# A change to a kernel

A Trainium2 kernel in Tile. Each change is traced through the code before it is run; then its result is given, and at the end why.

## The inputs

From the reference program:

~~~python
kernel_name = 'mk_adaln_d2_jaxref_r8_28c836'
~~~

The reference program's inputs, by name, type and shape:

~~~text
L0_attn_x: float32 [8, 256, 128]
L0_attn_w_qkv: float32 [384, 128]
L0_attn_w_gated: float32 [128, 128]
L0_attn_w_proj: float32 [128, 128]
L0_attn_gn_weight: float32 [128]
L0_attn_gn_bias: float32 [128]
L0_ffn_Wg: float32 [128, 8]
L0_ffn_W1: float32 [8, 128, 512]
L0_ffn_b1: float32 [8, 512]
L0_ffn_W2: float32 [8, 512, 128]
L0_ffn_b2: float32 [8, 128]
L0_c: float32 [8, 128]
L0_wmod: float32 [128, 768]
L1_attn_Wq: float32 [128, 128]
L1_attn_Wk: float32 [128, 128]
L1_attn_Wv: float32 [128, 128]
L1_attn_Wo: float32 [128, 128]
L1_ffn_router_w: float32 [8, 128]
L1_ffn_router_b: float32 [8]
L1_ffn_gate_w: float32 [8, 512, 128]
L1_ffn_up_w: float32 [8, 512, 128]
L1_ffn_down_w: float32 [8, 128, 512]
L1_c: float32 [8, 128]
L1_wmod: float32 [128, 768]
~~~

## The kernel

This version passes the check below. Parts that the changes do not touch are left out, as marked.

~~~python
from contextlib import ExitStack
import numpy as np
import concourse.bass as bass
import concourse.tile as tile
from concourse import mybir
from concourse.masks import make_causal_mask, make_identity
from concourse._compat import with_exitstack
FP = mybir.dt.float32
BF = mybir.dt.bfloat16
I32 = mybir.dt.int32
U32 = mybir.dt.uint32
AF = mybir.ActivationFunctionType
ALU = mybir.AluOpType
AX = mybir.AxisListType
P = 128
B, T, C = 8, 256, 128
NH, HD = 16, 8
NE, FF = 8, 512
NFC = FF // P
G = 4
GT = B * T // G
NTL = GT // P
HG = 2
HT = HG * NTL
NB = (2 * G * NTL * P + NE * (P - 1)) // P
EARLY = -(-(2 * HT * P - NE * (P - 1)) // P)
NS = (2 * HT * P + NE * (P - 1)) // P
LATE = NB - EARLY
CHUNKS = [(j, min(j + 3, EARLY)) for j in range(0, EARLY, 3)]
# ... lines 30 to 33 left out
AHEAD = 16
# ... lines 35 to 48 left out
def kernel_body(
# ... lines 50 to 59 left out
    l1_w: bass.AP,
    l1_wr: bass.AP,
    l1_br: bass.AP,
    l1_ew: bass.AP,
    l1_c: bass.AP,
    l1_wmod: bass.AP,
    rope: bass.AP,
    headcols: bass.AP,
    headdiag: bass.AP,
    headpairs: bass.AP,
    out: bass.AP,
):
    nc = tc.nc
    const = ctx.enter_context(tc.tile_pool(name="const", bufs=1))
    ew = ctx.enter_context(tc.tile_pool(name="ew", bufs=6))
    wk = ctx.enter_context(tc.tile_pool(name="wk", bufs=2))
    sm = ctx.enter_context(tc.tile_pool(name="sm", bufs=3))
    ps = ctx.enter_context(tc.tile_pool(name="ps", bufs=2, space=bass.MemoryType.PSUM))
    def load(name, src, tag=None):
        t = const.tile(list(src.shape), FP, tag=tag or name, name=name)
# ... lines 80 to 82 left out
    x_view = x_in.rearrange("(g t p) c -> g p t c", p=P, t=NTL)
    out_view = out.rearrange("(g t p) c -> g p t c", p=P, t=NTL)
    xg.append(load("x0", x_view[0]))
    c0_sb = load("c0", l0_c)
    wmod0_sb = load("wmod0", l0_wmod, "wmod")
    w0_sb = load("w0", l0_w)
    rope_sb = load("rope", rope)
    for g in range(1, G):
        xg.append(load(f"x{g}", x_view[g]))
    cols_sb = load("cols", headcols)
    diag_sb = load("diag", headdiag)
    pairs_sb = load("pairs", headpairs)
    gn_sb = load("gn", l0_gn)
    wg_sb = load("wg", l0_wg)
    b2_sb = load("b2", l0_b2)
    c1_sb = load("c1", l1_c)
    wmod1_sb = load("wmod1", l1_wmod, "wmod")
    w1a_sb = load("w1a", l1_w)
    wr_sb = load("wr", l1_wr)
    br_sb = const.tile([P, NE], FP, tag="br", name="br_sb")
# ... lines 103 to 108 stand in the diff
    nc.vector.tensor_copy(ident16, ident)
    cmask = const.tile([P, P], BF, tag="cmask", name="cmask")
    make_causal_mask(nc, cmask, mask_val=-1e30)
    tri = const.tile([P, P], FP, tag="tri", name="tri")
    nc.gpsimd.memset(tri, 1.0)
    nc.gpsimd.affine_select(
        out=tri, in_=tri, compare_op=ALU.is_ge, fill=0.0, base=0,
        pattern=[[1, P]], channel_multiplier=-1,
    )
    mhalf = const.tile([P, NTL], FP, tag="mhalf", name="mhalf")
    nc.gpsimd.memset(mhalf, -0.5)
    iota = const.tile([P, NE], FP, tag="iota", name="iota")
    nc.gpsimd.iota(iota, pattern=[[1, NE]], base=0, channel_multiplier=0,
                   allow_small_or_imprecise_dtypes=True)
    before16 = const.tile([P, P], BF, tag="before16", name="before16")
    upto = const.tile([P, NE, NE], FP, tag="upto", name="upto")
    marks = const.tile([P, 2, NE, HT], FP, tag="marks", name="marks")
    row16 = const.tile([P, P], BF, tag="row16", name="row16")
    block = const.tile([P, NB], FP, tag="block", name="block")
    token_row = const.tile([P, 1], FP, tag="token_row", name="token_row")
# ... lines 129 to 134 stand in the diff
        vtiles.append(vzt)
        vz.append(vzt[:, : 4 * P].rearrange("p (j c) -> p j c", j=4))
        vd.append(
            vzt.rearrange("p (j x) -> p j x", x=P + HD)[:, :, :P]
            .rearrange("p j (i m) -> p j i m", i=4)[:, :, :, :HD]
        )
    ones16 = const.tile([P, P], BF, tag="ones16", name="ones16")
    zmax, tag_no = [], [0]
    for u in range(2):
        zmax.append(const.tile([P, 4, 4, 32], BF, tag=f"zmax{u}", name=f"zmax{u}"))
    def bank(tag, name):
        return ps.tile([P, 512], FP, tag=tag, name=name, bufs=NSC if tag == "sc" else 8 - NSC)
    sides = []
    def tick():
        for side in list(sides):
            if next(side, True):
                sides.remove(side)
    def hop(step):
        for _ in range(PACE.get(step, 1)):
            yield
    def ticks(step):
        for _ in range(PACE.get(step, 1)):
            tick()
    def settle():
        while sides:
            tick()
    def blanks():
# ... lines 162 to 166 left out
        nc.gpsimd.affine_select(
            out=before16, in_=before16, compare_op=ALU.is_gt, fill=0.0, base=0,
            pattern=[[1, P]], channel_multiplier=-1,
        )
        nc.gpsimd.memset(upto, 1.0)
        nc.gpsimd.affine_select(
            out=upto, in_=upto, compare_op=ALU.is_ge, fill=0.0, base=0,
            pattern=[[1, NE], [-1, NE]], channel_multiplier=0,
        )
        for half in range(2):
            nc.gpsimd.iota(marks[:, half], pattern=[[0, NE], [P, HT]], base=P - 1 + half,
                           channel_multiplier=0, allow_small_or_imprecise_dtypes=True)
        nc.gpsimd.iota(row16, pattern=[[1, P]], base=0, channel_multiplier=0,
                       allow_small_or_imprecise_dtypes=True)
        nc.gpsimd.iota(block, pattern=[[1, NB]], base=0, channel_multiplier=0,
                       allow_small_or_imprecise_dtypes=True)
# ... lines 183 to 191 stand in the diff
            nc.gpsimd.memset(z, 0.0)
    made = {}
    def modulation(layer, c_sb, wmod_sb):
        sc = const.tile([P, B], FP, tag=f"sc{layer}", name=f"sc{layer}")
        nc.scalar.activation(sc, c_sb, AF.Silu)
        yield from hop("mod.silu")
        pm = bank("sc", f"pmod{layer}")
        pmv = pm[:, : 4 * B].rearrange("p (s b) -> p s b", s=4)
        for s in range(4):
            nc.tensor.matmul(pmv[:, s, :], lhsT=wmod_sb[:, s, :], rhs=sc, start=True, stop=True)
        mod = const.tile([P, 4, B], FP, tag=f"mod{layer}", name=f"mod{layer}")
# ... lines 203 to 205 left out
        gates = const.tile([P, B, 2, P], FP, tag=f"gates{layer}", name=f"gates{layer}")
        rows = const.tile([P, B, 2, P], FP, tag="rows", name=f"rows{layer}")
        made[layer] = (mod, gates, rows)
        for b in range(0, B, 2):
            yield from hop("mod.next")
            if b % 4 == 0:
                scb = wk.tile([P, 4, P], FP, tag="hm", name=f"scb{layer}_{b}")
                nc.vector.tensor_copy(scb, sc[:, b : b + 4].unsqueeze(2).to_broadcast([P, 4, P]))
                yield from hop("mod.scb")
            pg = bank("sc", f"pg{layer}_{b}")
# ... lines 216 to 223 left out
            nc.scalar.activation(size, pg, AF.Abs, scale=2.0)
            nc.vector.scalar_tensor_tensor(
                gates[:, b : b + 2].rearrange("p b s c -> p (b s c)"),
                size, 0.5, sign, ALU.max, ALU.mult,
            )
            yield from hop("mod.rows")
            pr = bank("sc", f"pr{layer}_{b}")
# ... lines 231 to 236 left out
            nc.scalar.copy(rows[:, b : b + 2, 0, :], prv[:, :, 0, :])
            nc.scalar.activation(rows[:, b : b + 2, 1, :], prv[:, :, 1, :], AF.Identity, bias=1.0)
    def transposed(key, tiles):
        pt = bank("sc", f"pt_{key}")
        for t, src in enumerate(tiles):
            nc.tensor.transpose(pt[:, t * P : (t + 1) * P], src, ident)
        return pt
    def inv_std(key, var, n):
        ve = sm.tile([P, n], FP, tag=f"ve{n}", name=f"ve_{key}")
        nc.vector.tensor_scalar(ve, var, EPS, None, ALU.add)
        rstd = sm.tile([P, n], FP, tag=f"rstd{n}", name=f"rstd_{key}")
# ... lines 248 to 262 stand in the diff
                nc.vector.tensor_scalar(
                    xn[:, t, :], xg[g][:, t, :], mv[:, t, 0:1], rstd[:, t : t + 1],
                    ALU.subtract, ALU.mult,
# ... lines 266 to 277 stand in the diff
        for n in range(2):
            b = 2 * g + n
            nc.scalar.activation(
                hT[:, n * T : (n + 1) * T], pt[:, n * T : (n + 1) * T], AF.Identity,
# ... lines 282 to 288 stand in the diff
        return p
    def by_token(name, hT, w):
        p = bank("sc", name)
        pv = p.rearrange("p (t c) -> p t c", t=NTL)
        for t in range(NTL):
            nc.tensor.matmul(
                pv[:, t, :], lhsT=hT[:, t * P : (t + 1) * P], rhs=w, start=True, stop=True
            )
        return pv
    def add_gated(key, g, gates, which, y, tmp=None, add=nc.gpsimd):
        if tmp is None:
            tmp = wk.tile([P, NTL, P], FP, tag="t3", name=f"res_{key}", bufs=1)
        for n in range(2):
            gt = gates[:, 2 * g + n, which, :].unsqueeze(1).to_broadcast([P, 2, P])
            nc.vector.tensor_tensor(
                tmp[:, 2 * n : 2 * n + 2, :], y[:, 2 * n : 2 * n + 2, :], gt, ALU.mult
            )
        add.tensor_tensor(xg[g], xg[g], tmp, ALU.add)
    def masked(name, src):
        nc.gpsimd.affine_select(
            out=src, in_=src, compare_op=ALU.is_ge, fill=0.0, base=0,
            pattern=[[0, 4], [1, P]], channel_multiplier=-1,
        )
    def placed(name, tag, src):
        z = wk.tile([P, 4, T], FP, tag=tag, name=name)
        for j in range(4):
            col = cols_sb[:, 0, j : j + 1]
            if j % 2 == 0:
                nc.scalar.activation(z[:, j, :], src, AF.Copy, scale=col)
            else:
                nc.gpsimd.tensor_scalar(z[:, j, :], src, col, 1.0, ALU.mult, ALU.mult)
# ... lines 320 to 323 left out
    routed, halfway = {}, {}
    def route(layer, half, ready, wr, bias):
        key = f"r{layer}_{half}"
        sh = [P, HT, NE]
        both = sm.tile([P, HT + 1, NE], BF, tag="both", name=f"both_{key}", bufs=2)
        nc.gpsimd.memset(both[:, HT, :], 0.0)
        lg = sm.tile(sh, FP, tag="lg", name=f"lg_{key}", bufs=2)
        mx = sm.tile(sh, FP, tag="mx", name=f"mx_{key}", bufs=2)
        mi = sm.tile(sh, U32, tag="mi", name=f"mi_{key}", bufs=2)
        for u in range(HG):
            g = HG * half + u
            while g not in ready:
                yield
            tiles = slice(u * NTL, (u + 1) * NTL)
            got = []
            hm = wk.tile([P, NTL, P], FP, tag="hm", name=f"hm_{key}_{u}")
            yield from modulated_norm(f"{key}_{u}", g, layer, SB, CB, got, hm)
            (hT,) = got
            p = bank("sc", f"plg_{key}_{u}")
            pv = p[:, : NTL * NE].rearrange("p (t e) -> p t e", t=NTL)
            for t in range(NTL):
# ... lines 345 to 351 stand in the diff
            if bias is None:
                nc.vector.tensor_copy(lg[:, tiles, :], pv)
            else:
                nc.vector.tensor_tensor(
                    lg[:, tiles, :], pv, bias.unsqueeze(1).to_broadcast([P, NTL, NE]), ALU.add
                )
# ... lines 358 to 364 stand in the diff
        for k in range(2):
            nc.vector.tensor_tensor(
                pick[:, k], iota.unsqueeze(1).to_broadcast(sh),
                at[:, k, :].unsqueeze(2).to_broadcast(sh), ALU.is_equal,
            )
        nc.vector.tensor_tensor(both[:, :HT, :], pick[:, 0], pick[:, 1], ALU.add)
# ... lines 371 to 377 stand in the diff
        for t in range(HT):
            nc.tensor.matmul(
                pc[:, t + 1 :, :], lhsT=ones16,
# ... lines 381 to 391 stand in the diff
            base2 = sm.tile([P, NE], FP, tag="base2", name=f"base2_{key}", bufs=1)
            past = sm.tile([P, 3, NE], FP, tag="past", name=f"past_{key}", bufs=1)
            known = sm.tile([P, NS], FP, tag="known", name=f"known_{key}", bufs=1)
            halfway[layer] = (left, base2, past, known)
        else:
# ... lines 397 to 403 stand in the diff
            nc.vector.tensor_tensor(total, count, left, ALU.add)
            count = total
        nc.vector.tensor_tensor(
            big, count.unsqueeze(2).to_broadcast([P, NE, HT]), marks[:, half], ALU.is_gt
        )
        need = sm.tile([P, NE], FP, tag="need", name=f"need_{key}", bufs=2)
        nc.vector.tensor_reduce(need, big, AX.X, ALU.add)
        nc.vector.tensor_tensor(big, upto, need.unsqueeze(1).to_broadcast([P, NE, NE]), ALU.mult)
        ends = sm.tile([P, NE], FP, tag="ends", name=f"ends_{key}", bufs=2)
        nc.vector.tensor_reduce(ends, big, AX.X, ALU.add)
# ... lines 414 to 420 stand in the diff
            all_full = ends[:, NE - 1 : NE]
            nc.vector.tensor_tensor(step, iota, ends, ALU.subtract)
            nc.vector.tensor_scalar(step, step, all_full, float(P), ALU.add, ALU.mult)
            nc.vector.scalar_tensor_tensor(
                over, need.unsqueeze(1).to_broadcast(sh), float(P), pos[:, :HT, :],
                ALU.mult, ALU.is_le,
            )
            nc.vector.tensor_tensor(
                over, over, step.unsqueeze(1).to_broadcast(sh), ALU.mult
            )
            nc.vector.scalar_tensor_tensor(
                at_slot, first.unsqueeze(1).to_broadcast(sh), float(P), pos[:, :HT, :],
                ALU.mult, ALU.add,
            )
        else:
            nc.vector.tensor_tensor(step, first, iota, ALU.subtract)
            nc.vector.tensor_scalar(step, step, float(NE - 1), float(P), ALU.add, ALU.mult)
            nc.vector.tensor_tensor(
                over, pos[:, :HT, :], left.unsqueeze(1).to_broadcast(sh), ALU.add
            )
            nc.vector.scalar_tensor_tensor(
                over, over, float(P), step.unsqueeze(1).to_broadcast(sh), ALU.is_ge, ALU.mult
            )
            nc.vector.tensor_tensor(
                at_slot, pos[:, :HT, :], base2.unsqueeze(1).to_broadcast(sh), ALU.add
            )
        nc.vector.tensor_tensor(at_slot, at_slot, over, ALU.add)
        mine = wk.tile([P, 2, HT, NE], FP, tag="mine", name=f"mine_{key}", bufs=1)
        nc.vector.tensor_tensor(
            mine, pick, at_slot.unsqueeze(1).to_broadcast([P, 2, HT, NE]), ALU.mult
        )
        slot_f = sm.tile([P, 2, HT], FP, tag="slf", name=f"slf_{key}", bufs=2)
        nc.vector.tensor_reduce(slot_f, mine, AX.X, ALU.add)
        slot = sm.tile([P, 2, HT], I32, tag="slot", name=f"slot_{key}")
        nc.vector.tensor_copy(slot, slot_f)
        row = sm.tile([P, 2, HT], I32, tag="row", name=f"row_{key}", bufs=2)
        nc.vector.tensor_tensor(row, slot, low_bits, ALU.bitwise_and)
        part = sm.tile([P, 2, 2, HT], FP, tag="part", name=f"part_{key}")
# ... lines 459 to 465 stand in the diff
        if half == 0:
            nc.vector.tensor_scalar(behind[:, 0, :], ends, token_row[:, 0:1], None, ALU.is_le)
            nc.vector.tensor_reduce(ex_f, behind[:, 0, :], AX.X, ALU.add)
            nc.vector.tensor_copy(ex, ex_f)
        else:
            nc.vector.tensor_tensor(past[:, 2, :], past[:, 2, :], ends, ALU.add)
            nc.vector.tensor_scalar(behind, past, token_row[:, 0:1], None, ALU.is_le)
# ... lines 473 to 479 stand in the diff
        )[..., :n_blocks]
        nc.vector.tensor_tensor(
            owner[:, 1],
            block[:, lo : lo + n_blocks].unsqueeze(1).unsqueeze(1).to_broadcast(per),
            part[:, 0].unsqueeze(3).to_broadcast(per), ALU.is_equal,
        )
        nc.vector.tensor_scalar(owner[:, 0], owner[:, 1], token_row[:, 0:1], None, ALU.mult)
# ... lines 487 to 493 stand in the diff
                for k in range(2):
                    hot = sm.tile([P, P], BF, tag="hot", name=f"hot_{key}_{k}_{t}", bufs=4)
                    nc.vector.tensor_scalar(
                        hot, row16, part[:, 1, k, t : t + 1], None, ALU.is_equal
                    )
                    hots.append(hot)
            if t == 2:
                pown = bank("sc", f"pown_{key}")[:, : 2 * n_blocks].rearrange(
                    "p (i j) -> p i j", i=2
                )
            if t >= 2:
                for k in range(2):
                    nc.tensor.matmul(
                        pown, lhsT=hots[2 * (t - 2) + k], rhs=owner[:, :, k, t - 2, :],
# ... lines 508 to 522 stand in the diff
            nc.vector.tensor_copy(past[:, 0, :], ends)
            nc.vector.tensor_scalar(past[:, 1, :], iota, all_full, 1.0, ALU.add, ALU.add)
# ... lines 525 to 539 stand in the diff
        j = gathered.get(layer, 0)
        q = CHUNK_OF[j]
        t = j - CHUNKS[q][0]
        if t == 0:
            raw[layer, q] = wk.tile(
                [P, NTL, P], FP, tag="xr", name=f"xr_{layer}_{q}", bufs=AHEAD // NTL
            )
        half = int(j >= EARLY)
        token = routed[layer, half][4]
        col = j - half * EARLY
        gathered[layer] = j + 1
        nc.gpsimd.indirect_dma_start(
            out=raw[layer, q][:, t, :], out_offset=None,
            in_=xs[: HT * P, :] if half == 0 else xs[:, :],
# ... lines 554 to 564 stand in the diff
            a, b = CHUNKS[q]
            while gathered[layer] < b:
                if known_rows(layer, gathered[layer]):
                    gather(layer)
                else:
                    tick()
            n = b - a
            key = f"{layer}_{q}"
            xr = raw[layer, q]
            pt = transposed(f"s{key}", [xr[:, t, :] for t in range(n)])
            xT = wk.tile([P, NTL, P], FP, tag="t2", name=f"xT_{key}")
            nc.scalar.copy(xT[:, :n, :].rearrange("p t c -> p (t c)"), pt[:, : n * P])
            return xT
        full = []
        def matrices(j):
            ex = routed[layer, int(j >= EARLY)][3]
            src = blob[bass.ds(
                nc.sync.value_load(ex[j : j + 1, 0:1], min_val=0, max_val=NE - 1), 1
# ... lines 583 to 588 left out
            wd = wk.tile([P, FF], FP, tag="a", name=f"wd_{layer}_{j}", bufs=8)
            nc.sync.dma_start(out=wd, in_=src[:, 2 * FF :])
            return we, wd
        def leave(j, w2, h, yr):
            py = bank("sc", f"py_{layer}_{j}")[:, :P]
            for fc in range(NFC):
                nc.tensor.matmul(
                    py, lhsT=h[:, fc, :], rhs=w2[:, fc * C : (fc + 1) * C],
                    start=(fc == 0), stop=(fc == NFC - 1),
# ... lines 598 to 651 stand in the diff
            if at < HT:
                if t == 0:
                    accs.append(wk.tile([P, NTL, P], FP, tag="y0", name=f"acc_{key}_{u}"))
                yk = wk.tile([P, 2, P], FP, tag="yk", name=f"yk_{key}_{at}", bufs=4)
                yks[at] = yk
                for k in range(2):
                    nc.gpsimd.indirect_dma_start(
                        out=yk[:, k, :], out_offset=None,
                        in_=ys[: NS * P, :] if half == 0 else ys[:, :],
                        in_offset=bass.IndirectOffsetOnAxis(
                            ap=slot[:, k, at : at + 1], axis=0
# ... lines 663 to 672 stand in the diff
                            pw[:NE, j * P : (j + 1) * P], gw[:, 0, u * NTL + j, :], ident
                        )
                    gwT = wk.tile([P, GT], FP, tag="t3", name=f"gwT_{key}_{u}", bufs=1)[:NE, :]
                    nc.scalar.copy(gwT, pw[:NE, :])
                yk, acc = yks[at - 2], accs[u]
# ... lines 678 to 684 stand in the diff
                acc[:, t, :], yk[:, 1, :], w[:, 1, at - 2 : at - 1], acc[:, t, :],
                ALU.mult, ALU.add,
            )
# ... lines 688 to 700 stand in the diff
        t1 = wk.tile([P, 2, T], FP, tag="t1", name=f"{name}_1")
        t2 = wk.tile([P, 2, T], FP, tag="t2", name=f"{name}_2")
        for dst, wt, i in ((t1, w, tab), (t2, ws, tab + 1)):
            p = by_channel(f"p{name}{i}", wt, hT).rearrange("p (b t) -> p b t", b=2)
            nc.vector.tensor_tensor(
                dst, p, rope_sb[:, i, :].unsqueeze(1).to_broadcast([P, 2, T]), ALU.mult
            )
        r = wk.tile([P, GT], FP, tag=name[0] + "r", name=name)
        nc.gpsimd.tensor_tensor(r.rearrange("p (b t) -> p b t", b=2), t1, t2, ALU.add)
        return r
    def retention(groups, finished):
        grp, row = {}, {}
        rows = [(g, n) for g in groups for n in range(2)]
        def project(g):
# ... lines 715 to 717 left out
            (hT,) = got
            qr = rotated(f"q{key}", WQ, WQS, hT, 0)
            yield from hop("a0.q")
            kr = rotated(f"k{key}", WK, WKS, hT, 2)
            yield from hop("a0.k")
            v = wk.tile([P, NTL, P], FP, tag="v0", name=f"v_{key}")
            nc.scalar.copy(v, by_token(f"pv_{key}", hT, WV))
            y = wk.tile([P, 2, T], FP, tag="y0", name=f"y_{key}")
            S = wk.tile([P, 2, P], FP, tag="S", name=f"S_{key}")
            grp[g] = (hT, qr, kr, v, S, y)
            yield from hop("a0.v")
            pk = bank("sc", f"pk_{key}")
# ... lines 730 to 734 left out
            pS = bank("sc", f"pS_{key}")
# ... lines 736 to 740 left out
            nc.vector.tensor_tensor(
                S, pS[:, : 2 * P].rearrange("p (b c) -> p b c", b=2),
                diag_sb[:, 0, :].unsqueeze(1).to_broadcast([P, 2, P]), ALU.mult,
            )
        def place(at):
# ... lines 746 to 749 left out
        def scores(at, c):
# ... lines 751 to 754 left out
            for i in range(4):
                part = slice(32 * i, 32 * i + 32)
                sc = bank("sc", f"rs_{g}_{n}_{c}_{i}").rearrange("p (j t) -> p j t", j=4)
                nc.tensor.matmul(
                    sc, lhsT=kr[part, t0 : t0 + P], rhs=z[part, :, c * P : (c + 1) * P],
# ... lines 760 to 773 left out
        def sums(at, c, as_):
# ... lines 775 to 783 left out
            for j in range(4):
                for i in range(4):
                    part = slice(32 * i, 32 * i + 32)
# ... lines 787 to 794 left out
        def normed(g, n):
            yield from hop("n.begin")
            key = f"a0_{g}"
            hT, y = grp[g][0], grp[g][5]
# ... lines 799 to 826 left out
            rstd = inv_std(f"gn{key}", pq[:, 0:2], 2)
# ... lines 828 to 845 left out
        for step, _ in enumerate(project(groups[0])):
# ... lines 847 to 849 left out
        for at, (g, n) in enumerate(rows):
# ... lines 851 to 868 left out
        for half in range(2):
# ... lines 870 to 884 left out
    class Attention:
# ... lines 886 to 933 left out
        def maxima(self, at, c, k):
            g, n = self.rows[at]
            row = self.row[at]
# ... lines 937 to 939 left out
            for i in range(4):
                sc = bank("sc", f"sm_{tag}_{i}").rearrange("p (j s) -> p j s", j=4)
                if k == c:
                    nc.tensor.matmul(
                        sc, lhsT=ident16, rhs=cmask.unsqueeze(1).to_broadcast([P, 4, P]),
# ... lines 945 to 948 left out
            for i in range(4):
                part = slice(32 * i, 32 * i + 32)
# ... lines 951 to 975 left out
                pt = ps.tile([P, 4, P], BF, tag="sc", name=f"pz_{g}_{n}_{c}", bufs=NSC)
# ... lines 977 to 984 left out
        def weights(self, at, c, k):
# ... lines 986 to 989 left out
            for i in range(4):
                part = slice(32 * i, 32 * i + 32)
                sc = bank("sc", f"se_{tag}_{i}").rearrange("p (j t) -> p j t", j=4)
# ... lines 993 to 995 left out
            for i in range(4):
                part = slice(32 * i, 32 * i + 32)
# ... lines 998 to 1008 left out
        def sums(self, at, c, k, es):
            g, n = self.rows[at]
            row = self.row[at]
# ... lines 1012 to 1067 left out
        def run(self):
            last = None
            rows = self.rows
            for at in range(len(rows)):
# ... lines 1072 to 1074 left out
                for r, (c, k) in enumerate(ROUNDS):
# ... lines 1076 to 1081 left out
                    ticks("att.maxima")
# ... lines 1083 to 1085 left out
                    if r == 0 and prep < len(rows):
                        self.place_k(prep)
                    if r == 1 and nxt < len(rows):
                        self.place_q(nxt)
                    ticks("att.sums")
            self.sums(*last)
    def hidden1(tag, we, xT):
        pg = bank("sc", f"pg_{tag}").rearrange("p (f t) -> p f t", f=NFC)
        pu = bank("sc", f"pu_{tag}").rearrange("p (f t) -> p f t", f=NFC)
        for i, p in enumerate((pg, pu)):
            for fc in range(NFC):
# ... lines 1097 to 1100 left out
        sg = wk.tile([P, NFC, P], FP, tag="t1", name=f"sg_{tag}")
        nc.scalar.activation(sg, pg, AF.Silu)
        h = wk.tile([P, NFC, P], FP, tag="hs", name=f"h_{tag}", bufs=3)
        nc.vector.tensor_tensor(h, pu, sg, ALU.mult)
        return h
    with tc.manual_schedule():
        sides.append(modulation(0, c0_sb, wmod0_sb))
        sides.append(blanks())
        kept, mixed, attended = set(), set(), set()
        def routing(half, *rest):
            yield from route(rest[0], half, *rest[1:])
            if half == 0:
                yield from begun(rest[0])
        for half in range(2):
            sides.append(routing(half, 0, kept, wg_sb, None))
        retention(range(G), kept.add)
        while 0 not in begin:
            tick()
        def later_modulation():
            while (0, 1) not in routed:
                yield
            yield from modulation(1, c1_sb, wmod1_sb)
# ... lines 1123 to 1133 stand in the diff
        while 1 not in begin:
# ... lines 1135 to 1142 stand in the diff
    p = np.arange(P)
    head, dim = p // HD, p % HD
    half = (dim // 2 * 2).astype(f)
    t = np.arange(T, dtype=f)
    inv_freq = (f(1.0) / f(10000.0) ** (half / f(HD))).astype(f)
    angle = (inv_freq[:, None] * t[None, :]).astype(np.float64)
    cos, sin = np.cos(angle), np.sin(angle)
    base = ((half + f(0.4) * f(HD)) / f(1.4 * HD)).astype(np.float64)
    power = (np.arange(T) - T // 2) / 512.0
    scale = base[:, None] ** power[None, :]
# ... lines 1153 to 1155 left out
    fq = scale * decay
    fk = HD**-0.5 / (scale * decay)
    rope = np.stack([cos * fq, sign * sin * fq, cos * fk, sign * sin * fk], axis=1).astype(f)
    place = (head[:, None] % 4 == np.arange(4)[None, :]).astype(np.float64)
    cols = np.stack([place, place * HD**-0.5], axis=1).astype(f)
    same = (head[:, None] == head[None, :]).astype(np.float64)
    diag = np.stack([same, same / HD], axis=1).astype(f)
    pairs = np.zeros((P, 2, 2, P))
    for c in range(P):
        at = 32 * (c // 32) + 16 * (c // HD % 2)
# ... lines 1166 to 1168 left out
def _laid_out(i):
    a = {k: np.asarray(v) for k, v in i.items()}
    pairs = np.arange(C) ^ 1
    wq, wk, wv = np.split(a["L0_attn_w_qkv"], 3, axis=0)
    l0_w = [wq.T, wq[pairs].T, wk.T, wk[pairs].T, wv.T, a["L0_attn_w_gated"].T, a["L0_attn_w_proj"].T]
    l1_w = [a[f"L1_attn_{n}"].T for n in ("Wq", "Wk", "Wv", "Wo")]
    def mods(w):
        return w.reshape(C, 6, C)[:, list(MOD_ORDER), :]
    return {
        "x_in": a["L0_attn_x"].reshape(B * T, C),
        "l0_w": np.stack(l0_w, axis=1),
        "l0_gn": np.stack([a["L0_attn_gn_weight"], a["L0_attn_gn_bias"]], axis=1),
        "l0_wg": a["L0_ffn_Wg"],
        "l0_ew": np.concatenate(
# ... lines 1183 to 1187 left out
            axis=2,
# ... lines 1189 to 1195 left out
        "l1_ew": np.concatenate(
# ... lines 1197 to 1201 left out
            axis=2,
# ... lines 1203 to 1207 left out
def kernel(**inputs):
# ... lines 1209 to 1212 left out
    for name, a in _laid_out(inputs).items():
        a = np.ascontiguousarray(a)
        arrays[f"in_{name}_dram"] = a
        args.append(
            nc.dram_tensor(
# ... lines 1218 to 1220 left out
    args.append(nc.dram_tensor("out_0_dram", (B * T, C), FP, kind="ExternalOutput").ap())
# ... lines 1222 to 1225 left out
~~~

## The check

Each version is built for the chip and then run in the instruction-level simulator with its race detector on. The run must end, and the outputs must be finite and agree with the reference within bounds. A version can fail by a data race, a semaphore race, a deadlock, NaN or inf, wrong values, a read of memory that it has not written, or a refusal by the build. The simulator fills memory that was never written with NaN and refuses most reads of bytes that still belong to an earlier tile. Tile gives a tile its slot at its first write; tiles of one tag take their slots in the order in which the code first writes them, while other ready work may be reordered; a deadlock over slots is found when the kernel is built.

## Change 1, to the kernel above

~~~diff
--- before.py
+++ after.py
@@ -103,6 +103,7 @@
     nc.sync.dma_start(out=br_sb, in_=l1_br.partition_broadcast(P))
     xs = tc.dram_tile([G * GT, C], FP, name="xs")
     ys = tc.dram_tile([NB * P, C], FP, name="ys")
+    yt = tc.dram_tile([NB * P + 2 * G * GT, C], FP, name="yt")
     ident = const.tile([P, P], FP, tag="ident", name="ident")
     make_identity(nc, ident)
     ident16 = const.tile([P, P], BF, tag="ident16", name="ident16")
@@ -129,6 +130,8 @@
     token_tile = const.tile([P, 2, 2, HT], FP, tag="token_tile", name="token_tile")
     low_bits = const.tile([P, 2, HT], I32, tag="low_bits", name="low_bits")
     seven = const.tile([P, 1], I32, tag="seven", name="seven")
+    slot_no = const.tile([P, NB], FP, tag="slot_no", name="slot_no")
+    token_bits = const.tile([P, LATE], I32, tag="token_bits", name="token_bits")
     vz, vd, vtiles = [], [], []
     for t in range(NTL):
         vzt = const.tile([P, 4 * (P + HD)], FP, tag=f"vz{t}", name=f"vz{t}")
@@ -183,9 +186,13 @@
         nc.gpsimd.iota(token_row, pattern=[[0, 1]], base=0, channel_multiplier=1,
                        allow_small_or_imprecise_dtypes=True)
         for half in range(2):
-            nc.gpsimd.iota(token_tile[:, half], pattern=[[0, 2], [1, HT]], base=half * HT,
-                           channel_multiplier=0, allow_small_or_imprecise_dtypes=True)
+            nc.gpsimd.iota(token_tile[:, half], pattern=[[2 * HT, 2], [1, HT]],
+                           base=NB + half * HT, channel_multiplier=0,
+                           allow_small_or_imprecise_dtypes=True)
         nc.gpsimd.iota(low_bits, pattern=[[0, 2], [0, HT]], base=P - 1, channel_multiplier=0)
+        nc.gpsimd.iota(slot_no, pattern=[[P, NB]], base=0, channel_multiplier=1,
+                       allow_small_or_imprecise_dtypes=True)
+        nc.gpsimd.iota(token_bits, pattern=[[0, LATE]], base=2 * HT * P - 1, channel_multiplier=0)
         nc.gpsimd.iota(seven, pattern=[[0, 1]], base=NE - 1, channel_multiplier=0)
         yield from hop("blanks")
         for z in zmax:
@@ -248,15 +255,16 @@
         nc.gpsimd.tensor_tensor(rstd, ve, mhalf[:, :n], ALU.pow)
         return rstd
     def modulated_norm(key, g, layer, shift, scale, got, hm=None):
+        part = key[: 4 if key[0] == "r" else 2]
         st = sm.tile([P, NTL, 6], FP, tag="lnst", name=f"lnst_{key}", bufs=2)
         mv = sm.tile([P, NTL, 2], FP, tag="lnmv", name=f"lnmv_{key}")
         for t in range(NTL):
             nc.vector.bn_stats(st[:, t, :], xg[g][:, t, :])
-        yield from hop(f"{key[:2]}.stats")
+        yield from hop(f"{part}.stats")
         for t in range(NTL):
             nc.vector.bn_aggr(mv[:, t, :], st[:, t, :])
         rstd = inv_std(key, mv[:, :, 1], NTL)
-        yield from hop(f"{key[:2]}.rstd")
+        yield from hop(f"{part}.rstd")
         xn = wk.tile([P, NTL, P], FP, tag="xn", name=f"xn_{key}")
         for n in range(2):
             for t in (2 * n, 2 * n + 1):
@@ -266,12 +274,12 @@
                 )
             if hm is not None:
                 b, rows = 2 * g + n, made[layer][2]
-                part = hm[:, 2 * n : 2 * n + 2, :]
+                rows_n = hm[:, 2 * n : 2 * n + 2, :]
                 sc, sh = (rows[:, b, i, :].unsqueeze(1).to_broadcast([P, 2, P]) for i in (1, 0))
-                nc.gpsimd.tensor_tensor(part, xn[:, 2 * n : 2 * n + 2, :], sc, ALU.mult)
-                nc.gpsimd.tensor_tensor(part, part, sh, ALU.add)
-            yield from hop(f"{key[:2]}.xn")
-        yield from hop(f"{key[:2]}.turn")
+                nc.gpsimd.tensor_tensor(rows_n, xn[:, 2 * n : 2 * n + 2, :], sc, ALU.mult)
+                nc.gpsimd.tensor_tensor(rows_n, rows_n, sh, ALU.add)
+            yield from hop(f"{part}.xn")
+        yield from hop(f"{part}.turn")
         pt = transposed(key, [xn[:, t, :] for t in range(NTL)])
         hT = wk.tile([P, GT], FP, tag="hT", name=f"hT_{key}", bufs=3)
         mod = made[layer][0]
@@ -282,7 +290,7 @@
                 bias=mod[:, shift, b : b + 1], scale=mod[:, scale, b : b + 1],
             )
         got.append(hT)
-        yield from hop(f"{key[:2]}.hT")
+        yield from hop(f"{part}.hT")
     def by_channel(name, w, hT):
         p = bank("sc", name)
         nc.tensor.matmul(p, lhsT=w, rhs=hT, start=True, stop=True)
@@ -345,7 +353,7 @@
                 nc.tensor.matmul(
                     pv[:, t, :], lhsT=hT[:, t * P : (t + 1) * P], rhs=wr, start=True, stop=True
                 )
-            yield from hop(f"r{layer}.logits")
+            yield from hop(f"{key}.logits")
             nc.scalar.dma_start(
                 out=xs.rearrange("(g t p) c -> g p t c", p=P, t=NTL)[g], in_=hm
             )
@@ -358,7 +366,7 @@
             for t in range(u * NTL, (u + 1) * NTL):
                 nc.vector.max(mx[:, t, :], lg[:, t, :])
                 nc.vector.max_index(mi[:, t, :], mx[:, t, :], lg[:, t, :])
-            yield from hop(f"r{layer}.top")
+            yield from hop(f"{key}.top")
         at = sm.tile([P, 2, HT], FP, tag="at", name=f"at_{key}", bufs=2)
         nc.vector.tensor_copy(at, mi[:, :, 0:2].rearrange("p t k -> p k t"))
         pick = wk.tile([P, 2, HT, NE], FP, tag="pick", name=f"pick_{key}")
@@ -371,7 +379,7 @@
         w = sm.tile([P, 4, HT], FP, tag="w2", name=f"w2_{key}")
         d, e = w[:, 2, :], w[:, 3, :]
         nc.vector.tensor_tensor(d, mx[:, :, 1], mx[:, :, 0], ALU.subtract)
-        yield from hop(f"r{layer}.both")
+        yield from hop(f"{key}.both")
         nc.scalar.activation(e, d, AF.Exp)
         pc = bank("sc", f"pc_{key}")[:, : (HT + 1) * NE].rearrange("p (t e) -> p t e", e=NE)
         nc.tensor.matmul(pc, lhsT=before16, rhs=both, start=True, stop=False, skip_group_check=True)
@@ -381,11 +389,11 @@
                 rhs=both[:, t, :].unsqueeze(1).to_broadcast([P, HT - t, NE]),
                 start=False, stop=(t == HT - 1), skip_group_check=True,
             )
-        yield from hop(f"r{layer}.count")
+        yield from hop(f"{key}.count")
         nc.vector.tensor_scalar(d, e, 1.0, None, ALU.add)
         nc.vector.reciprocal(w[:, 0, :], d)
         nc.vector.tensor_tensor(w[:, 1, :], e, w[:, 0, :], ALU.mult)
-        pos = sm.tile([P, HT + 1, NE], FP, tag="pos", name=f"pos_{key}", bufs=2)
+        pos = sm.tile([P, HT + 1, NE], FP, tag="pos", name=f"pos_{key}", bufs=1)
         nc.vector.tensor_copy(pos, pc)
         if half == 0:
             left = sm.tile([P, NE], FP, tag="left", name=f"left_{key}", bufs=1)
@@ -397,7 +405,7 @@
             while layer not in halfway:
                 yield
             left, base2, past, known = halfway[layer]
-        big = sm.tile([P, NE, NE], FP, tag="big", name=f"big_{key}", bufs=2)
+        big = sm.tile([P, NE, NE], FP, tag="big", name=f"big_{key}", bufs=1)
         count = pos[:, HT, :]
         if half == 1:
             total = sm.tile([P, NE], FP, tag="total", name=f"total_{key}", bufs=1)
@@ -414,7 +422,7 @@
         first = sm.tile([P, NE], FP, tag="first", name=f"first_{key}", bufs=2)
         nc.vector.tensor_tensor(first, ends, need, ALU.subtract)
         step = sm.tile([P, NE], FP, tag="step", name=f"step_{key}", bufs=2)
-        yield from hop(f"r{layer}.ends")
+        yield from hop(f"{key}.ends")
         at_slot = sm.tile(sh, FP, tag="lg", name=f"as_{key}", bufs=2)
         over = sm.tile(sh, FP, tag="over", name=f"over_{key}", bufs=1)
         if half == 0:
@@ -459,7 +467,7 @@
         nc.vector.tensor_copy(part[:, 1], row)
         nc.vector.tensor_tensor(part[:, 0], slot_f, part[:, 1], ALU.subtract)
         nc.vector.tensor_scalar(part[:, 0], part[:, 0], 1.0 / P, None, ALU.mult)
-        yield from hop(f"r{layer}.part")
+        yield from hop(f"{key}.part")
         ex = sm.tile([P, 1], I32, tag="ex", name=f"ex_{key}")
         ex_f = sm.tile([P, 1], FP, tag="exf", name=f"exf_{key}", bufs=1)
         behind = sm.tile([P, 3, NE], FP, tag="behind", name=f"behind_{key}", bufs=1)
@@ -473,7 +481,7 @@
             nc.vector.tensor_reduce(ex_f, behind, AX.XY, ALU.add)
             nc.vector.tensor_scalar(ex, ex_f, float(3 * NE - 1), None, ALU.min)
             nc.vector.tensor_tensor(ex, ex, seven, ALU.bitwise_and)
-        lo, n_blocks = ((0, NS), (EARLY, LATE))[half]
+        lo, n_blocks, fills = ((0, NS, EARLY), (EARLY, LATE, LATE))[half]
         per = [P, 2, HT, n_blocks]
         owner = wk.tile(
             [P, 2, 2, HT, LATE], BF, tag="owner", name=f"owner_{key}", bufs=1
@@ -487,7 +495,7 @@
         nc.vector.tensor_tensor(
             owner[:, 1], owner[:, 1], token_tile[:, half].unsqueeze(3).to_broadcast(per), ALU.mult
         )
-        yield from hop(f"r{layer}.owner")
+        yield from hop(f"{key}.owner")
         hots = []
         for t in range(HT + 2):
             if t < HT:
@@ -508,15 +516,32 @@
                         start=(t == 2 and k == 0), stop=(t == HT + 1 and k == 1),
                     )
             if t % 2 == 1:
-                yield from hop(f"r{layer}.hot")
-        token = sm.tile([P, LATE], I32, tag="token", name=f"token_{key}")
+                yield from hop(f"{key}.hot")
+        token = sm.tile([P, LATE], I32, tag="token", name=f"token_{key}", bufs=2)[:, :fills]
+        place = None
         low = sm.tile([P, LATE], FP, tag="low", name=f"low_{key}", bufs=1)[:, :n_blocks]
-        nc.vector.tensor_copy(low, pown[:, 0, :])
         if half == 0:
+            nc.vector.tensor_copy(low, pown[:, 0, :])
             nc.vector.scalar_tensor_tensor(
                 known, pown[:, 1, :], float(P), low, ALU.mult, ALU.add
             )
-            nc.vector.tensor_copy(token[:, :EARLY], known[:, :EARLY])
+        else:
+            n = NS - EARLY
+            nc.vector.tensor_tensor(low[:, :n], pown[:, 0, :n], known[:, EARLY:], ALU.add)
+            nc.vector.tensor_copy(low[:, n:], pown[:, 0, n:])
+            nc.vector.scalar_tensor_tensor(
+                low, pown[:, 1, :], float(P), low, ALU.mult, ALU.add
+            )
+        who = sm.tile([P, LATE], FP, tag="who", name=f"who_{key}", bufs=1)[:, :fills]
+        nc.vector.tensor_tensor(
+            who, (known, low)[half][:, :fills], slot_no[:, lo : lo + fills], ALU.max
+        )
+        if layer == 1:
+            place = sm.tile([P, LATE], I32, tag="place", name=f"place_{key}", bufs=2)[:, :fills]
+            nc.vector.tensor_copy(place, who)
+        nc.vector.tensor_scalar(token, who, float(-NB * P), None, ALU.add)
+        nc.vector.tensor_tensor(token, token, token_bits[:, :fills], ALU.bitwise_and)
+        if half == 0:
             nc.vector.scalar_tensor_tensor(left, need, -float(P), pos[:, HT, :], ALU.mult, ALU.add)
             nc.vector.tensor_scalar(base2, iota, all_full, float(P), ALU.add, ALU.mult)
             nc.vector.tensor_tensor(base2, base2, left, ALU.add)
@@ -525,15 +550,10 @@
             nc.vector.tensor_scalar(
                 past[:, 2, :], all_full.to_broadcast([P, NE]), float(NE), None, ALU.add
             )
-        else:
-            n = NS - EARLY
-            nc.vector.tensor_tensor(low[:, :n], low[:, :n], known[:, EARLY:], ALU.add)
-            nc.vector.scalar_tensor_tensor(
-                token, pown[:, 1, :], float(P), low, ALU.mult, ALU.add
-            )
-        yield from hop(f"r{layer}.token")
-        routed[layer, half] = (slot, w, pick, ex, token)
+        yield from hop(f"{key}.token")
+        routed[layer, half] = (slot, w, pick, ex, token, place)
     raw, begin, gathered = {}, set(), {}
+    written, read = [], []
     def known_rows(layer, j):
         return (layer, int(j >= EARLY)) in routed
     def gather(layer):
@@ -554,11 +574,12 @@
             in_offset=bass.IndirectOffsetOnAxis(ap=token[:, col : col + 1], axis=0),
         )
     def begun(layer):
-        for j in range(EARLY):
+        while gathered.get(layer, 0) < EARLY:
             gather(layer)
-            if j == CHUNKS[0][1] - 1:
+            if gathered[layer] == CHUNKS[0][1]:
                 begin.add(layer)
             yield from hop("begun")
+    paced = const.tile([1, 1], FP, tag="paced", name="paced")
     def experts(layer, blob, hidden, half_left):
         ys_view = ys.rearrange("(j p) c -> p j c", p=P)
         def turn(q):
@@ -598,54 +619,114 @@
                 )
             a, b = CHUNKS[CHUNK_OF[j]]
             nc.vector.tensor_copy(yr[:, j - a, :], py)
-            if j == b - 1:
+            if layer == 1:
+                full.append((j, j + 1, yr[:, j - a : j - a + 1, :]))
+            elif j == b - 1:
                 full.append((a, b, yr))
+        def scatter(j, yr):
+            half = int(j >= EARLY)
+            col = j - half * EARLY
+            inst = nc.gpsimd.indirect_dma_start(
+                out=yt[:, :],
+                out_offset=bass.IndirectOffsetOnAxis(
+                    ap=routed[layer, half][5][:, col : col + 1], axis=0
+                ),
+                in_=yr[:, 0, :], in_offset=None,
+            )
+            for other in written:
+                tc.declare_no_dep(inst.ins, other, reason="no two slots share a row")
+            written.append(inst.ins)
+            if j >= NS:
+                for other in read:
+                    tc.declare_no_dep(inst.ins, other, reason="rows of the other half")
         def store():
             for a, b, yr in full:
+                if layer == 1:
+                    scatter(a, yr)
+                    if b == NS:
+                        half_left()
+                    continue
                 nc.scalar.dma_start(out=ys_view[:, a:b, :], in_=yr[:, : b - a, :])
                 if b == NS:
                     half_left()
             full.clear()
         xT = {0: turn(0)}
         hiddens = []
-        def onward(j):
+        def onward(j, h):
             b = gathered[layer]
             if b < NB and known_rows(layer, b) and CHUNK_OF[b] < CHUNK_OF[j] + AHEAD // NTL:
+                nc.gpsimd.tensor_copy(paced, h[0:1, NFC - 1, 0:1])
                 gather(layer)
         for j in range(NB):
             q = CHUNK_OF[j]
             a, b = CHUNKS[q]
-            onward(j)
             if j == a:
                 yr = wk.tile([P, NTL, P], FP, tag="yr", name=f"yr_{layer}_{q}")
             we, w2 = matrices(j)
             h = hidden(f"{layer}_{j}", we, xT[q][:, j - a, :])
-            ticks(f"e{layer}.hidden")
+            stage = f"e{layer}_{(j >= EARLY) + (j >= NS)}"
+            if gathered[layer] < j + 2 * NTL:
+                onward(j, h)
+            ticks(f"{stage}.hidden")
             store()
             if len(hiddens) == PACE.get(f"e{layer}.behind", 1):
                 leave(*hiddens.pop(0))
-            onward(j)
-            ticks(f"e{layer}.leave")
+            onward(j, h)
+            ticks(f"{stage}.leave")
             if j == min(a + 2, b - 1) and q + 1 < len(CHUNKS):
                 xT[q + 1] = turn(q + 1)
             hiddens.append((j, w2, h, yr))
         for more in hiddens:
             leave(*more)
         store()
-    def combined(layer, half, finished, add=nc.gpsimd):
-        key = f"c{layer}_{half}"
-        slot, w, pick, _, _ = routed[layer, half]
-        yield from hop(f"c{layer}.begin")
-        gates = made[layer][1]
-        if layer == 0:
-            gw = wk.tile([P, 2, HT, NE], FP, tag="mine", name=f"gw_{key}", bufs=1)
+    def summed(half, finished, add=nc.gpsimd):
+        key = f"c1_{half}"
+        w = routed[1, half][1]
+        yt_view = yt[NB * P :, :].rearrange("(k t p) c -> p k t c", k=2, p=P)
+        yield from hop(f"{key}.begin")
+        units, accs = [], []
+        for at in range(HT // 2):
+            yk = wk.tile([P, 2, 2, P], FP, tag="xr", name=f"yk_{key}_{at}", bufs=AHEAD // NTL)
+            t = half * HT + 2 * at
             for k in range(2):
-                nc.vector.tensor_tensor(
-                    gw[:, k], pick[:, k], w[:, k, :].unsqueeze(2).to_broadcast([P, HT, NE]),
-                    ALU.mult,
-                )
-            nc.vector.tensor_tensor(gw[:, 0], gw[:, 0], gw[:, 1], ALU.add)
-            yield from hop("c0.gw")
+                inst = nc.sync.dma_start(out=yk[:, k], in_=yt_view[:, k, t : t + 2, :])
+                if half == 0:
+                    for other in written[NS:]:
+                        tc.declare_no_dep(inst.ins, other, reason="rows of the other half")
+                    read.append(inst.ins)
+            units.append(yk)
+            yield from hop(f"{key}.load")
+        yield from hop(f"{key}.loaded")
+        for at in range(HT):
+            u, t = divmod(at, NTL)
+            if t == 0:
+                acc = wk.tile([P, NTL, P], FP, tag="y0", name=f"acc_{key}_{u}")
+            yk = units[at // 2]
+            nc.scalar.activation(
+                acc[:, t, :], yk[:, 0, at % 2, :], AF.Copy, scale=w[:, 0, at : at + 1]
+            )
+            nc.vector.scalar_tensor_tensor(
+                acc[:, t, :], yk[:, 1, at % 2, :], w[:, 1, at : at + 1], acc[:, t, :],
+                ALU.mult, ALU.add,
+            )
+            yield from hop(f"{key}.scale")
+            if t == NTL - 1:
+                g = HG * half + u
+                add_gated(f"{key}_{u}", g, made[1][1], 1, acc, acc, add)
+                yield from hop(f"{key}.out")
+                finished(g)
+    def combined(half, finished):
+        key = f"c0_{half}"
+        slot, w, pick, _, _, _ = routed[0, half]
+        yield from hop(f"{key}.begin")
+        gates = made[0][1]
+        gw = wk.tile([P, 2, HT, NE], FP, tag="mine", name=f"gw_{key}", bufs=1)
+        for k in range(2):
+            nc.vector.tensor_tensor(
+                gw[:, k], pick[:, k], w[:, k, :].unsqueeze(2).to_broadcast([P, HT, NE]), ALU.mult
+            )
+        nc.vector.tensor_tensor(gw[:, 0], gw[:, 0], gw[:, 1], ALU.add)
+        yield from hop(f"{key}.gw")
         yks, accs = {}, []
         for at in range(HT + 2):
             u, t = divmod(at, NTL)
@@ -663,10 +744,10 @@
                         ),
                     )
                     if k == 0:
-                        yield from hop(f"c{layer}.gather")
+                        yield from hop(f"{key}.gather")
             if at >= 2:
                 u, t = divmod(at - 2, NTL)
-                if layer == 0 and t == NTL - 2:
+                if t == NTL - 2:
                     pw = bank("sc", f"pw_{key}_{u}")
                     for j in range(NTL):
                         nc.tensor.transpose(
@@ -678,7 +759,7 @@
                 nc.scalar.activation(
                     acc[:, t, :], yk[:, 0, :], AF.Copy, scale=w[:, 0, at - 2 : at - 1]
                 )
-            yield from hop(f"c{layer}.scale")
+            yield from hop(f"{key}.scale")
             if at < 2:
                 continue
             nc.vector.scalar_tensor_tensor(
@@ -688,13 +769,10 @@
             if t < NTL - 1:
                 continue
             g = HG * half + u
-            if layer == 0:
-                pb = by_token(f"pb_{key}_{u}", gwT, b2_sb)
-                yield from hop("c0.b2")
-                nc.vector.tensor_tensor(acc, acc, pb, ALU.add)
-            add_gated(f"{key}_{u}", g, gates, 1, acc, acc, add)
-            if layer == 1:
-                yield from hop("c1.out")
+            pb = by_token(f"pb_{key}_{u}", gwT, b2_sb)
+            yield from hop(f"{key}.b2")
+            nc.vector.tensor_tensor(acc, acc, pb, ALU.add)
+            add_gated(f"{key}_{u}", g, gates, 1, acc, acc)
             finished(g)
     WQ, WQS, WK, WKS, WV, WG, WP = (w0_sb[:, i, :] for i in range(7))
     def rotated(name, w, ws, hT, tab):
@@ -1123,11 +1201,11 @@
         sides.append(later_modulation())
         attn = Attention(range(G), mixed, attended.add)
         def prepared():
-            sides.append(combined(0, 0, mixed.add))
+            sides.append(combined(0, mixed.add))
             sides.append(attn.opening())
         experts(0, l0_ew, hidden0, prepared)
         settle()
-        sides.append(combined(0, 1, mixed.add))
+        sides.append(combined(1, mixed.add))
         for half in range(2):
             sides.append(routing(half, 1, attended, wr_sb, br_sb))
         attn.run()
@@ -1135,8 +1213,8 @@
             tick()
         def leaves(queue):
             return lambda g: queue.dma_start(out=out_view[g], in_=xg[g])
-        experts(1, l1_ew, hidden1, lambda: sides.append(combined(1, 0, leaves(nc.scalar))))
-        sides.append(combined(1, 1, leaves(nc.sync), nc.vector))
+        experts(1, l1_ew, hidden1, lambda: sides.append(summed(0, leaves(nc.scalar))))
+        sides.append(summed(1, leaves(nc.sync), nc.vector))
         settle()
 def _constants():
     f = np.float32
~~~

### Trace

1. The hunks, in order.
- DRAM `yt` of NB*P + 2*G*GT rows.
- Constants `slot_no` and `token_bits`; `token_tile` refilled with offset NB and stride 2*HT over k.
- `modulated_norm`: `part` becomes a string and the old view becomes `rows_n`. Hop names change in `route`.
- `pos` and `big` go to bufs=1, `token` to 2; `who` and `place` are new tags.
- Token arithmetic is rewritten and `routed` has six fields.
- `begun` becomes a while loop; `paced` is added.
- Layer 1 scatters through `place` into `yt`, with `declare_no_dep`.
- `onward` copies one element of `h`, then gathers.
- `summed` reads `yt` into tag "xr"; `combined` keeps layer 0 only.

2. Constants. GT=512, NTL=4, HT=8. NB=(4096+1016)//128=39. EARLY=ceil(1032/128)=9. NS=3064//128=23. LATE=30. `yt` has 4992+4096=9088 rows.

3. Are the new tile numbers exact in bfloat16? `token_tile` holds 39+8*half+16*k+t, at most 39+8+16+7=70, and `token_row` is at most 127. Both are integers below 256, so `owner` holds them exactly, and the one-hot sum in `pown` has one contribution per slot. Multiplying by P and adding the row gives 4992+2048k+1024half+128t+p, at most 9087. In bounds.

4. Empty slots. `known` or `low` is 0 there, and `who` takes the max with `slot_no`=128j+p, at most 4991. Real rows start at 4992, so a real value always wins and an empty slot goes to its own scratch row. No two slots share a row.

5. Gather index: `token = (who - 4992) & 2047`. For k=1 the 2048 is masked off, leaving 1024half+128t+p. A negative value masked with 2047 stays in 0..2047. Half 1 gathers from `xs[:, :]`, 2048 rows. Half 0 gathers from `xs[: HT * P, :]`, 1024 rows: could an empty early slot exceed that? Full blocks number at least ceil((2048-8*127)/128)=9, and `over` sends partial blocks after `all_full`, so blocks 0..8 hold no empty slot. This closes. The AND has int32 on both sides.

6. Widths. Half 0: `known` is 23 wide, `known[:, :9]` against `slot_no[:, 0:9]`, `token_bits[:, :9]`. Half 1: n=14, `low[:, :14]` adds `known[:, 9:]`, and `low[:, 14:]` copies 16 columns. Then `pown[:, 1, :]*128 + low` covers slots from either half, since each slot has one owner or none. Each instruction takes at most one tensor from PSUM, as the Trainium skill's PSUM page requires. `slot_no[:, 9:39]` is 30 wide.

7. First writers. `slot_no` and `token_bits` are filled in `blanks` before its second `hop("blanks")`, long before `route` passes its norms. `place` is written in layer 1 before `routed` is set. `paced` is only written.

8. `pos` with one buffer. Half 0 reads `pos` last when forming `left`; half 1 first writes its `pos` before `while layer not in halfway`. Could half 1 write first? It reads `left` in the same stretch, with no yield once `halfway` is set, and `halfway` is set well before half 0 writes `left`. So the ordering needed for `pos` is one that `left` already needs. Hop names changed, and the lines holding PACE are left out, so the exact spacing cannot be formed. In layer 1, groups 1 and 3 are separated by four rows of attention with ticks in each round, against about nine hops. No failure follows from printed lines. `big` is written after that point and read at once.

9. Space. Added: `slot_no` 160, `token_bits` 128, `paced` 32, `who` 128, `place` 256, total 704 bytes with padding to 32. Removed: `pos` 288, `big` 256, `token` 128, total 672. Growth is 32 bytes per partition; the total cannot be formed.

10. `token` with two buffers: r1_0 follows r0_0, whose readers are the gathers of blocks 0..8 in layer 0, and r1_1 follows r0_1, read up to block 38 of layer 0. Layer 1 routing starts after `experts(0)`.

11. Scatter ordering. Writers carry no mutual dependency, which step 4 justifies. Reads in `summed(0)` take rows 4992+2048k+128t with t in 0..7, only half 0 rows. Are those all in blocks below 23? Partial blocks occupy all_full..all_full+7. All_full=16 means no partials, and 15 ends at 22. So scatters 0..22 cover them, and only `written[NS:]` is excluded. `half_left()` comes after `scatter(22)`. Later scatters with j>=23 carry half 1 rows or scratch rows, so excluding `read` is right. `summed(1)` excludes nothing. Every real row is written by then. Whether the builder keeps all 23 writers as dependencies of a read is not printed.

12. `paced`. `h[0:1, NFC-1, 0:1]` is one SBUF element, legal on GpSimd. `h` is live, because `leave` of the current block comes in a later iteration. Its slot of tag "hs" waits for that copy too.

13. Tag "xr", four slots, now shared by raw chunks and four `yk` tiles. `half_left` fires near j=25, where gathers stand near 33. Raw chunks not yet turned then number about two, so two `yk` tiles fit at once. The others wait for a turned chunk or for scaling.

14. Could that close a cycle? Scaling of unit 0 needs only its own loads and `acc`, yet is emitted after all four loads. If the fourth load waits on the sync queue ahead of the weights of the next block, ScalarE's Silu for that block precedes the scaling, and a cycle is conceivable under strict issue order. Other ready work may be reordered, so weights can go ahead of a load without a slot, and the pace values are left out. By data alone there is no cycle: a raw chunk waits for scaling of a loaded `yk`. A risk, not a finding.

15. Remaining. `yt_view` splits 4096 rows into k=2, t=16, p=128; `yk[:, k]` is [P,2,P], matching. `combined` unpacks six fields, and `summed` takes index 1. `begun` adds the layer at gathered 3. Names `scatter`, `written` and `read` resolve.

16. Weighing. The arithmetic, bounds and rows close. Ranked by likelihood, the open points are the slot order of "xr" (deadlock), then the declared missing dependencies (race). The riskiest access is the `summed(0)` read of `yt`, closed by `for other in written[NS:]`, which leaves the 23 needed writers in place. The forecast is a pass.

Verdict before the run: it passes the check (chance of passing: 66 in 100).

### Result

The version deadlocked.

~~~text
DeadlockException: Deadlock detected!
Tile xr_1_10_7051 (needed by I-7054, InstDMACopy from kernel.py::571) is waiting for a slot of tag 'xr' of pool 'wk' (bufs=4); all of that tag's slots are held by xr_1_9_6873, yk_c1_0_0_6991, yk_c1_0_1_7007, yk_c1_0_2_7038.
If the tiles on a line above must be live at the same time, raise bufs= for their tag or give some of them another tag.
  line 1300, in kernel: with tile.TileContext(nc) as tc:
~~~

## Trying a fix

The gather into `xr_1_10` waits for one of four `xr` slots, held by `xr_1_9` and three `yk_c1_0` tiles. In `summed`, all four loads precede the first `nc.scalar.activation`, so when this gather is written no reader of the three `yk` tiles has been written. The fourth load comes later on the sync queue, ahead of the expert weights that later Silus and the turn of `xr_1_9` need; the scalings follow those Silus. Step 14 sensed this cycle but left it open. The line that sets it off is `tag="xr"` on `yk`. A repair must separate these tiles from the raw chunks and write each scaling before its slot is wanted again. The existing tag `yk`, four slots of `[P, 2, P]`, supplies this without extra space.

~~~diff
--- before.py
+++ after.py
@@ -685,27 +685,30 @@
         yt_view = yt[NB * P :, :].rearrange("(k t p) c -> p k t c", k=2, p=P)
         yield from hop(f"{key}.begin")
-        units, accs = [], []
-        for at in range(HT // 2):
-            yk = wk.tile([P, 2, 2, P], FP, tag="xr", name=f"yk_{key}_{at}", bufs=AHEAD // NTL)
-            t = half * HT + 2 * at
-            for k in range(2):
-                inst = nc.sync.dma_start(out=yk[:, k], in_=yt_view[:, k, t : t + 2, :])
+        yks = {}
+        for ahead in range(HT + 1):
+            if ahead < HT:
+                yk = wk.tile([P, 2, P], FP, tag="yk", name=f"yk_{key}_{ahead}", bufs=4)
+                inst = nc.sync.dma_start(out=yk, in_=yt_view[:, :, half * HT + ahead, :])
                 if half == 0:
                     for other in written[NS:]:
                         tc.declare_no_dep(inst.ins, other, reason="rows of the other half")
                     read.append(inst.ins)
-            units.append(yk)
-            yield from hop(f"{key}.load")
-        yield from hop(f"{key}.loaded")
-        for at in range(HT):
+                yks[ahead] = yk
+                if ahead % 2 == 1:
+                    yield from hop(f"{key}.load")
+            if ahead == 0:
+                continue
+            if ahead == 1:
+                yield from hop(f"{key}.loaded")
+            at = ahead - 1
             u, t = divmod(at, NTL)
             if t == 0:
                 acc = wk.tile([P, NTL, P], FP, tag="y0", name=f"acc_{key}_{u}")
-            yk = units[at // 2]
+            yk = yks[at]
             nc.scalar.activation(
-                acc[:, t, :], yk[:, 0, at % 2, :], AF.Copy, scale=w[:, 0, at : at + 1]
+                acc[:, t, :], yk[:, 0, :], AF.Copy, scale=w[:, 0, at : at + 1]
             )
             nc.vector.scalar_tensor_tensor(
-                acc[:, t, :], yk[:, 1, at % 2, :], w[:, 1, at : at + 1], acc[:, t, :],
+                acc[:, t, :], yk[:, 1, :], w[:, 1, at : at + 1], acc[:, t, :],
                 ALU.mult, ALU.add,
             )
~~~

Raw chunks again have all four `xr` slots. Each `summed` holds at most two `yk` tiles without a written reader, so even both halves together need four, and every slot wait points to work written earlier. The tag keeps its size of 1024 bytes per slot, and each half still issues eight loads. The remaining risks are the declared missing dependencies on `yt`, which the build may have stopped short of testing. A pass is likelier than not. Chance of passing: 77 in 100.

The patched version passed the check.

The pass confirms that moving the `yk` tiles out of "xr" and placing each scaling one load behind removes the deadlock. The queue path through the weights stays inferred, since the build named no instruction on it, and the lines that hold `PACE` and the rest of `CHUNKS` are left out. The patch cures the fault, and the patched version was not run on a chip. It gives up `yk` tiles that each cover two blocks of 128 tokens, and four tiles loaded ahead of the first scaling. Tag and loop order were not tested apart, so the run does not show that a repair must change both, as the text before the patch says.

## Why change 1 failed

The rules that decide the case: tiles of one tag take their slots in the order of their first writes, which is the check's own rule; a slot is free only after its tile's last use; and under `with tc.manual_schedule():` each engine issues its instructions in the order written.

The guard `CHUNK_OF[b] < CHUNK_OF[j] + AHEAD // NTL` sizes "xr" for raw chunks alone. Before the change the token tiles were in tag "yk", with scalings written between their gathers, so the two producers never competed.

On a chip. The build stops while the instructions are being ordered, so no program exists and nothing reaches a chip.

The trace in hindsight. Step 13 counted "Raw chunks not yet turned then number about two, so two `yk` tiles fit at once" and did not interleave the tag's first writes. A third `yk` can fit once a chunk is turned. What the step missed is the raw chunk that asks for a slot next, before any scaling is written.

Step 14 drew the likely cycle, then set it aside as "A risk, not a finding", because "By data alone there is no cycle". It relied on reordering without asking whether `with tc.manual_schedule():` limits it, and data dependence does not settle slots. The `units` loop was the warning: four tiles before any release, in a tag of four that another producer also uses.

The second open point of step 16, the `declare_no_dep` lines, stands in the patched version too, which the check accepted.

To carry over. When a change puts tiles of a second producer into a tag, above all one that a lookahead already sizes to its full `bufs`, list the tag's first writes in code order across both producers, and ask what frees a slot before each one. Under `tc.manual_schedule()`, treat the queue that a load without a slot blocks as part of the cycle unless printed code rules it out.
